# Index loads moved from the scalar queue to the sync queue, with the sync engine's per-chunk step and store lag rearranged

A Trainium2 kernel in raw Bass, reviewed for correctness before it was run.

## The reference

~~~python
import numpy as np
import jax
import jax.numpy as jnp
def _softmax(x, axis=-1):
    return jax.nn.softmax(x, axis=axis)
def _gelu(x):
    return jax.nn.gelu(x, approximate=True)
def _silu(x):
    return jax.nn.silu(x)
def _sigmoid(x):
    return jax.nn.sigmoid(x)
def _layernorm(x, axis=-1, eps=1e-05):
    m = jnp.mean(x, axis=axis, keepdims=True)
    v = jnp.var(x, axis=axis, keepdims=True)
    return (x - m) / jnp.sqrt(v + eps)
def _scatter_add(tgt, idx, src, axis=0):
    return tgt.at[idx].add(src)
def _segment_sum(src, seg, n):
    return jax.ops.segment_sum(src, seg, n)
kernel_name = 'mk_gnn_preln_d1_gnn_r32_a978c8'
def setup_inputs(seed: int=0):
    np.random.seed(seed)
    _w = jnp.asarray
    def _rec_inputs():
        import jax
        import jax.numpy as jnp
        _gk = jax.random.key(seed)
        x = -0.000202 + 1 * jax.random.normal(jax.random.fold_in(_gk, 1), (3125, 64), jnp.float32)
        src = jax.random.randint(jax.random.fold_in(_gk, 2), (100000,), 0, 3125, jnp.int32)
        dst = jnp.minimum((3125 * jax.random.uniform(jax.random.fold_in(_gk, 3), (100000,)) ** 2.0).astype(jnp.int32), 99999)
        _o = jnp.argsort(dst, stable=True)
        src = src[_o]
        dst = dst[_o]
        edge_attr_64 = -5.16925e-05 + 1.00005 * jax.random.normal(jax.random.fold_in(_gk, 11), (100000, 64), jnp.float32)
        return (x, src, dst, edge_attr_64)
    x, src, dst, edge_attr_64 = _rec_inputs()
    def _L0_gnn_setup():
        import jax, jax.numpy as jnp
        import numpy as np
        N = 3125
        E = 50000
        C = 64
        H = 64
        L = 4
        EPS_MSG = 1e-07
        LN_EPS = 1e-05
        def _layernorm(x, g, b):
            mu = jnp.mean(x, axis=-1, keepdims=True)
            var = jnp.mean(jnp.square(x - mu), axis=-1, keepdims=True)
            return (x - mu) * jax.lax.rsqrt(var + LN_EPS) * g + b
        def _genconv(h, edge_attr, src, dst, w1, b1, g1, bb1, w2, b2, t):
            msg = jax.nn.relu(h[src] + edge_attr) + EPS_MSG
            m = msg * t
            seg_max = jax.lax.stop_gradient(jax.ops.segment_max(m, dst, num_segments=N))
            ex = jnp.exp(m - seg_max[dst])
            denom = jax.ops.segment_sum(ex, dst, num_segments=N)
            alpha = ex / (denom[dst] + 1e-16)
            agg = jax.ops.segment_sum(msg * alpha, dst, num_segments=N)
            out = h + agg
            z = jax.nn.relu(_layernorm(out @ w1 + b1, g1, bb1))
            return z @ w2 + b2
        key = jax.random.key(seed)
        ks = jax.random.split(key, 16)
        s = 0.05
        return {'x': jax.random.normal(ks[0], (N, C), jnp.float32), 'edge_index': jax.random.randint(ks[1], (2, E), 0, N, jnp.int32), 'edge_attr': jax.random.normal(ks[2], (E, C), jnp.float32), 'enc_node_w': jax.random.normal(ks[3], (C, H), jnp.float32) * s, 'enc_node_b': jnp.zeros((H,), jnp.float32), 'enc_edge_w': jax.random.normal(ks[4], (C, H), jnp.float32) * s, 'enc_edge_b': jnp.zeros((H,), jnp.float32), 'ln_g': jnp.ones((L, H), jnp.float32), 'ln_b': jnp.zeros((L, H), jnp.float32), 'mlp1_w': jax.random.normal(ks[5], (L, H, 2 * H), jnp.float32) * s, 'mlp1_b': jnp.zeros((L, 2 * H), jnp.float32), 'mlp_ln_g': jnp.ones((L, 2 * H), jnp.float32), 'mlp_ln_b': jnp.zeros((L, 2 * H), jnp.float32), 'mlp2_w': jax.random.normal(ks[6], (L, 2 * H, H), jnp.float32) * s, 'mlp2_b': jnp.zeros((L, H), jnp.float32), 't': jnp.ones((L,), jnp.float32)}
    _L0_gnn_all = _L0_gnn_setup()
    _L0_gnn_in = {k: v for k, v in _L0_gnn_all.items() if k in ('enc_node_w', 'enc_node_b', 'enc_edge_w', 'enc_edge_b', 'ln_g', 'ln_b', 'mlp1_w', 'mlp1_b', 'mlp_ln_g', 'mlp_ln_b', 'mlp2_w', 'mlp2_b', 't')}
    del _L0_gnn_all
    return {'x': x, 'src': src, 'dst': dst, 'edge_attr_64': edge_attr_64, 'L0_gnn_enc_node_w': _L0_gnn_in['enc_node_w'], 'L0_gnn_enc_node_b': _L0_gnn_in['enc_node_b'], 'L0_gnn_enc_edge_w': _L0_gnn_in['enc_edge_w'], 'L0_gnn_enc_edge_b': _L0_gnn_in['enc_edge_b'], 'L0_gnn_ln_g': _L0_gnn_in['ln_g'], 'L0_gnn_ln_b': _L0_gnn_in['ln_b'], 'L0_gnn_mlp1_w': _L0_gnn_in['mlp1_w'], 'L0_gnn_mlp1_b': _L0_gnn_in['mlp1_b'], 'L0_gnn_mlp_ln_g': _L0_gnn_in['mlp_ln_g'], 'L0_gnn_mlp_ln_b': _L0_gnn_in['mlp_ln_b'], 'L0_gnn_mlp2_w': _L0_gnn_in['mlp2_w'], 'L0_gnn_mlp2_b': _L0_gnn_in['mlp2_b'], 'L0_gnn_t': _L0_gnn_in['t']}
def reference(x, src, dst, edge_attr_64, L0_gnn_enc_node_w, L0_gnn_enc_node_b, L0_gnn_enc_edge_w, L0_gnn_enc_edge_b, L0_gnn_ln_g, L0_gnn_ln_b, L0_gnn_mlp1_w, L0_gnn_mlp1_b, L0_gnn_mlp_ln_g, L0_gnn_mlp_ln_b, L0_gnn_mlp2_w, L0_gnn_mlp2_b, L0_gnn_t):
    import jax
    import jax.numpy as jnp
    def _L0_gnn_ref(x, edge_index, edge_attr, enc_node_w, enc_node_b, enc_edge_w, enc_edge_b, ln_g, ln_b, mlp1_w, mlp1_b, mlp_ln_g, mlp_ln_b, mlp2_w, mlp2_b, t):
        import jax, jax.numpy as jnp
        import numpy as np
        N = 3125
        E = 50000
        C = 64
        H = 64
        L = 4
        EPS_MSG = 1e-07
        LN_EPS = 1e-05
        def _layernorm(x, g, b):
            mu = jnp.mean(x, axis=-1, keepdims=True)
            var = jnp.mean(jnp.square(x - mu), axis=-1, keepdims=True)
            return (x - mu) * jax.lax.rsqrt(var + LN_EPS) * g + b
        def _genconv(h, edge_attr, src, dst, w1, b1, g1, bb1, w2, b2, t):
            msg = jax.nn.relu(h[src] + edge_attr) + EPS_MSG
            m = msg * t
            seg_max = jax.lax.stop_gradient(jax.ops.segment_max(m, dst, num_segments=N))
            ex = jnp.exp(m - seg_max[dst])
            denom = jax.ops.segment_sum(ex, dst, num_segments=N)
            alpha = ex / (denom[dst] + 1e-16)
            agg = jax.ops.segment_sum(msg * alpha, dst, num_segments=N)
            out = h + agg
            z = jax.nn.relu(_layernorm(out @ w1 + b1, g1, bb1))
            return z @ w2 + b2
        src, dst = (edge_index[0], edge_index[1])
        h = x @ enc_node_w + enc_node_b
        e = edge_attr @ enc_edge_w + enc_edge_b
        h = _genconv(h, e, src, dst, mlp1_w[0], mlp1_b[0], mlp_ln_g[0], mlp_ln_b[0], mlp2_w[0], mlp2_b[0], t[0])
        for i in range(1, L):
            z = jax.nn.relu(_layernorm(h, ln_g[i], ln_b[i]))
            h = h + _genconv(z, e, src, dst, mlp1_w[i], mlp1_b[i], mlp_ln_g[i], mlp_ln_b[i], mlp2_w[i], mlp2_b[i], t[i])
        return jax.nn.relu(_layernorm(h, ln_g[0], ln_b[0]))
    edge_index = jnp.stack([src, dst])
    h = jnp.maximum(_layernorm(x, axis=-1), 0.0)
    x = x + _L0_gnn_ref(h, edge_index, edge_attr_64, L0_gnn_enc_node_w, L0_gnn_enc_node_b, L0_gnn_enc_edge_w, L0_gnn_enc_edge_b, L0_gnn_ln_g, L0_gnn_ln_b, L0_gnn_mlp1_w, L0_gnn_mlp1_b, L0_gnn_mlp_ln_g, L0_gnn_mlp_ln_b, L0_gnn_mlp2_w, L0_gnn_mlp2_b, L0_gnn_t)
    return x
_drawn_inputs = setup_inputs
def setup_inputs(seed=0):
    import zlib
    import numpy as np
    out = dict(_drawn_inputs(seed))
    spreads = {'L0_gnn_enc_node_b': (0.0, 0.1),
     'L0_gnn_enc_edge_b': (0.0, 0.1),
     'L0_gnn_ln_g': (1.0, 0.2),
     'L0_gnn_ln_b': (0.0, 0.1),
     'L0_gnn_mlp1_b': (0.0, 0.1),
     'L0_gnn_mlp_ln_g': (1.0, 0.2),
     'L0_gnn_mlp_ln_b': (0.0, 0.1),
     'L0_gnn_mlp2_b': (0.0, 0.1),
     'L0_gnn_t': (1.0, 0.2)}
    factors = {}
    for name, (base, spread) in spreads.items():
        noise = np.random.default_rng([zlib.crc32(name.encode()), seed]).standard_normal(out[name].shape)
        drawn = base * np.exp(spread * noise) if base else spread * noise
        out[name] = jnp.asarray(drawn.astype(out[name].dtype))
    for name, factor in factors.items():
        out[name] = (out[name] * factor).astype(out[name].dtype)
    return out
~~~

## The kernel before

This version passed the check below.

Parts that the change does not touch are left out, as marked.

~~~python
import concourse.bass as bass
from concourse import mybir
from contextlib import ExitStack
F32 = mybir.dt.float32
BF16 = mybir.dt.bfloat16
I32 = mybir.dt.int32
U32 = mybir.dt.uint32
ALU = mybir.AluOpType
ACT = mybir.ActivationFunctionType
AX = mybir.AxisListType
N, H, E, L = 3125, 64, 100000, 4
H2 = 2 * H
MSG_EPS, DEN_EPS, LN_EPS = 1e-07, 1e-16, 1e-05
ROUND = 12582912.0
FAR = -1.0e30
P = 128
SUB = 4
CH = P * SUB
NCH = 98
HALF = NCH * CH
HALF_AT = E - HALF
assert HALF_AT <= HALF and NCH % 2 == 0
CUT_COL = (HALF_AT - 1) - (NCH - 1) * CH
assert 0 <= CUT_COL < CH
SW_SHIFT = HALF - HALF_AT
NP, NK = 125, 25
assert NP * NK == N
GW = 4
GROUPS = [(k, min(GW, NK - k)) for k in range(0, NK, GW)]
NG = len(GROUPS)
ECOLS = E // NP
HB = 10
NHB = ECOLS // HB
assert NHB % 2 == 0 and NHB * HB == ECOLS and NHB <= NCH - 4
SB = 500
NSB = E // SB
assert NSB * SB == E
EMPTY_ROW = 2 * HALF
PRE = 2
def program(nc, x, src, dst, attr, enc_w, enc_b, edge_w, edge_b, ln_g, ln_b, w1, b1, g1, bb1, w2, b2, t, out):
    ctx = ExitStack()
    with ctx:
        ctx.enter_context(nc.allow_non_contiguous_dma(reason="columns of parameters"))
        def sb(name, shape, dt=F32):
            return ctx.enter_context(nc.sbuf_tensor(name, shape, dt))
        def pb(name, shape, dt=F32):
            return ctx.enter_context(nc.psum_tensor(name, shape, dt))
        def sem(name):
            return ctx.enter_context(nc.semaphore(name))
        z_rows = nc.dram_tensor("z_rows", (N, H), F32, kind="Internal").ap()
        sw_rows = nc.dram_tensor("sw_rows", (2 * HALF + 1, 2 * H), F32, kind="Internal").ap()
        max_cols = nc.dram_tensor("max_cols", (H, HALF), F32, kind="Internal").ap()
        fall_rows = nc.dram_tensor("fall_rows", (2, HALF), BF16, kind="Internal").ap()
        rank_of = nc.dram_tensor("rank_of", (E,), I32, kind="Internal").ap()
        src_sorted = nc.dram_tensor("src_sorted", (E, 1), I32, kind="Internal").ap()
        dst_sorted = nc.dram_tensor("dst_sorted", (E, 1), I32, kind="Internal").ap()
        attr_sorted = nc.dram_tensor("attr_sorted", (E, H), F32, kind="Internal").ap()
# ... lines 58 to 80 left out
        lnb_now = sb("lnb_now", [NP, H])
        idx_in = [sb(f"idx_in{s}", [P, 2, SUB], I32) for s in range(2)]
        row_idx = sb("row_idx", [NP, NK], I32)
        has_edges = sb("has_edges", [NP, NK])
        seam_end = sb("seam_end", [1, 1], I32)
        seam_fall = sb("seam_fall", [H, 1])
        def two(name, shape, dt=F32):
            return [sb(f"{name}{s}", shape, dt) for s in range(2)]
        attr_in = two("attr_in", [P, SUB, 2, H])
        fall_in = two("fall_in", [2, CH], BF16)
        zsrc = two("zsrc", [P, SUB, 2, H])
        attr_t = two("attr_t", [P, CH])
        r = two("r", [P, CH])
# ... lines 94 to 96 left out
        M = two("M", [P, CH + 1])
        S = two("S", [P, CH])
        W = two("W", [P, CH])
        sw_out = two("sw_out", [P, 2, SUB, 2, H])
        seam_m = sb("seam_m", [H, 2])
        seam_x = sb("seam_x", [H, 1])
# ... lines 103 to 124 left out
        fall_sb = sb("fall_sb", [NCH, 2, CH], BF16)
        dst_cols = sb("dst_cols", [NP, ECOLS], I32)
        dst_f = sb("dst_f", [NP, ECOLS])
        hi_f = sb("hi_f", [NP, ECOLS])
        hi_b = sb("hi_b", [NP, ECOLS], BF16)
        lo_b = sb("lo_b", [NP, ECOLS], BF16)
        count_i = sb("count_i", [NP, NP], I32)
        count_b = sb("count_b", [NP, NP], BF16)
# ... lines 133 to 144 left out
        drop_flag = sb("drop_flag", [1, 1])
        unsorted_i = sb("unsorted_i", [1, 1], I32)
        node_i = sb("node_i", [NP, NK], I32)
        node_f = sb("node_f", [NP, NK])
# ... lines 149 to 158 left out
        rank_row = sb("rank_row", [1, SB], I32)
        rank_cols = sb("rank_cols", [NP, ECOLS], I32)
        src_cols = sb("src_cols", [NP, ECOLS], I32)
        move_attr = sb("move_attr", [NP, H])
        move_rank = sb("move_rank", [NP, 1], I32)
# ... lines 164 to 182 left out
        seam_known = sem("seam_known")
        order_step, order_tp, order_known = sem("order_step"), sem("order_tp"), sem("order_known")
        block_in, block_seen, rank_summed, rank_mm, rank_ready, rank_stored, rank_base, rank_base_mm = (
            sem(n) for n in ("block_in", "block_seen", "rank_summed", "rank_mm", "rank_ready", "rank_stored", "rank_base", "rank_base_mm"))
        cols_in, move_in, move_ready, moved, move_free, resorted_in = (
            sem(n) for n in ("cols_in", "move_in", "move_ready", "moved", "move_free", "resorted_in"))
        enc_in, enc_tp, enc_sb, enc_mm, enc_out = (sem(n) for n in ("enc_in", "enc_tp", "enc_sb", "enc_mm", "enc_out"))
        z_ready, z_stored = sem("z_ready"), sem("z_stored")
        layer_par = sem("layer_par")
        idx_loaded = [sem(f"idx_loaded{s}") for s in range(2)]
        loads = [sem(f"loads{s}") for s in range(2)]
        gathered = [sem(f"gathered{s}") for s in range(2)]
        m_stored = [sem(f"m_stored{s}") for s in range(2)]
        sw_stored = [sem(f"sw_stored{s}") for s in range(2)]
# ... lines 197 to 207 left out
        back_tp = sem("back_tp")
        back_sb = sem("back_sb")
        seam_in, seam_max, seam_exp, seam_done, seam_stored = (sem(n) for n in ("seam_in", "seam_max", "seam_exp", "seam_done", "seam_stored"))
        node_in = [sem(f"node_in{j}") for j in range(NG)]
        agg_done = sem("agg_done")
        node_tp = sem("node_tp")
        node_t_sb = sem("node_t_sb")
        y_mm = sem("y_mm")
        mv1_done = sem("mv1_done")
        sd1_done = sem("sd1_done")
        y_hat_done = sem("y_hat_done")
        hat_tp = sem("hat_tp")
        hid_done = sem("hid_done")
        o_mm = sem("o_mm")
        mv2_done = sem("mv2_done")
        sd2_done = sem("sd2_done")
        rs1_done, rs2_done, z_hat_done = sem("rs1_done"), sem("rs2_done"), sem("z_hat_done")
        out_ready, out_stored = sem("out_ready"), sem("out_stored")
        sp_passed, pool_passed, pe_passed, act_passed = (sem(f"{n}_passed") for n in ("sp", "pool", "pe", "act"))
        N_PAR = 2 + 9 + 4 + 2
        def done(turn):
            return turn + (1 + PRE)
        def value(engine, v):
            return v if isinstance(v, int) else engine.snap(v)
        def edge_rows(ap, h, first):
            return ap[bass.ds(first, CH), :].rearrange("(p t) c -> p t c", t=SUB)
        block = ctx.enter_context(nc.Block())
        @block.sync
        def _(sp):
            sp.dma_start(x_in[:, :, :], x.rearrange("(p k) c -> p k c", k=NK)).then_inc(x_loaded, 16)
            def load_windows(table, signal):
                for h in range(2):
                    first = h * HALF_AT
                    sp.dma_start(dst_win[:, h, 1:], table[first:first + HALF].rearrange("(q j) -> q j", j=CH)).then_inc(signal, 16)
                    tail = table[first:first + HALF - CH].rearrange("(q j) -> q j", j=CH)
                    sp.dma_start(dst_win[1:NCH, h, 0:1], tail[:, CH - 1:CH]).then_inc(signal, 16)
                sp.dma_start(seam_dst[:, :], table[HALF_AT - 1:HALF_AT + 1][None, :].to_broadcast([H, 2])).then_inc(signal, 16)
            load_windows(dst, dst_in)
            sp.dma_start(dst_cols[:, :], dst.rearrange("(p c) -> p c", c=ECOLS)).then_inc(cols_in, 16)
            sp.wait_ge(order_known, 1)
            unsorted = sp.value_load(unsorted_i[0:1, 0:1], min_val=0, max_val=1)
            with sp.If(unsorted != 0):
                sp.sem_inc(rank_stored, 16)
                for sweep in range(2):
                    with sp.Fori(0, NSB) as b:
                        turn = sp.snap(b + sweep * NSB)
                        sp.wait_ge(block_seen, turn + 1)
                        sp.sem_inc(sp_passed, 1)
                        sp.dma_start(dst_all[:, :], dst[bass.ds(b * SB, SB)][None, :].to_broadcast([NP, SB])).then_inc(block_in, 16)
                        if sweep:
                            sp.wait_ge(rank_ready, b + 1)
                            sp.sem_inc(sp_passed, 1)
                            sp.dma_start(rank_of[bass.ds(b * SB, SB)][None, :], rank_row[:, :]).then_inc(rank_stored, 16)
                sp.wait_ge(rank_stored, 16 * (NSB + 1))
                sp.dma_start(rank_cols[:, :], rank_of.rearrange("(p c) -> p c", c=ECOLS)).then_inc(cols_in, 16)
                sp.dma_start(src_cols[:, :], src.rearrange("(p c) -> p c", c=ECOLS)).then_inc(cols_in, 16)
                with sp.Fori(0, ECOLS) as c:
                    sp.wait_ge(move_free, c + 1)
                    sp.sem_inc(sp_passed, 1)
                    sp.dma_start(move_attr[:, :], attr.rearrange("(p c) h -> p c h", c=ECOLS)[:, bass.ds(c, 1), :].rearrange("p o h -> p (o h)")).then_inc(move_in, 16)
                sp.wait_ge(move_free, ECOLS + 1)
                load_windows(dst_sorted.rearrange("e o -> (e o)"), resorted_in)
            def load(first_edge, s):
                with sp.If(unsorted != 0):
                    for h in range(2):
                        sp.dma_start(attr_in[s][:, :, h, :], edge_rows(attr_sorted, h, first_edge + h * HALF_AT)).then_inc(loads[s], 16)
                with sp.Else():
                    for h in range(2):
                        sp.dma_start(attr_in[s][:, :, h, :], edge_rows(attr, h, first_edge + h * HALF_AT)).then_inc(loads[s], 16)
                sp.dma_start(fall_in[s][:, :], fall_rows[:, bass.ds(first_edge, CH)]).then_inc(loads[s], 16)
            def store_m(first_edge, s, g):
                sp.wait_ge(m_done, done(g))
                sp.sem_inc(sp_passed, 1)
                sp.dma_start(max_cols[:, bass.ds(first_edge, CH)], M[s][H:P, 1:CH + 1]).then_inc(m_stored[s], 16)
            def store_sw(first_edge, s, g):
                sp.wait_ge(back_sb, 2 * g + 2 * (1 + PRE))
                for h in range(2):
                    sp.dma_start(edge_rows(sw_rows, h, first_edge + h * HALF).rearrange("p t c -> p (t c)"),
                                 sw_out[s][:, h, :, :, :].rearrange("p t s c -> p (t s c)")).then_inc(sw_stored[s], 16)
            for s in range(2):
                sp.sem_inc(m_stored[s], 16)
                sp.sem_inc(sw_stored[s], 32)
            sp.wait_ge(z_ready, 1)
            sp.dma_start(z_rows.rearrange("(p k) c -> p k c", k=NK), z[:, :, :]).then_inc(z_stored, 16)
            sp.wait_ge(fall_ready, 1)
            for h in range(2):
                sp.dma_start(fall_rows[h, :].rearrange("(q j) -> q j", j=CH), fall_sb[:, h, :]).then_inc(fall_stored, 16)
            sp.dma_start(sw_rows[EMPTY_ROW:EMPTY_ROW + 1, :], zero_row[:, :]).then_inc(fall_stored, 16)
            sp.wait_ge(fall_stored, 48)
            for s in range(2):
                load(s * CH, s)
            def layer(l, seam_at):
                def step(first, g, s, load_at=None, sw=True):
                    at = first + 2 * CH if load_at is None else load_at
                    sp.wait_ge(attr_tp, done(g))
                    sp.sem_inc(sp_passed, 1)
                    load(at, s)
                    store_m(first, s, g)
                    if sw:
                        store_sw(first - 2 * CH, s, g - 2)
                g0 = value(sp, l * NCH)
                for c in range(2):
                    step(c * CH, g0 + c, c, sw=False)
                with sp.Fori(1, NCH // 2 - 1) as i:
                    first, g = sp.snap(i * (2 * CH)), sp.snap(g0 + i * 2)
                    for s in range(2):
                        step(first + s * CH, g + s, s)
                for c in range(NCH - 2, NCH):
                    step(c * CH, g0 + c, c % 2, load_at=(c % 2) * CH)
                for c in range(NCH - 2, NCH):
                    store_sw(c * CH, c % 2, g0 + c)
                if seam_at is None:
                    sp.wait_ge(seam_known, 1)
                    seam_at = sp.value_load(seam_end[0:1, 0:1], min_val=0, max_val=HALF - 1)
                q = value(sp, l * (NCH // 2))
                for s in range(2):
                    sp.wait_ge(sw_stored[s], q * 32 + 32 * (NCH // 2 + 1))
                    sp.wait_ge(m_stored[s], q * 16 + 16 * (NCH // 2 + 1))
                sp.sem_inc(sp_passed, 1)
                sp.dma_start(seam_m[:, 1:2], max_cols[:, bass.ds(seam_at, 1)]).then_inc(seam_in, 16)
                seam_row_ap = sw_rows[bass.ds(seam_at + HALF, 1), :].rearrange("o (s c) -> c (o s)", s=2)
                sp.dma_start(seam_sw1[:, :], seam_row_ap).then_inc(seam_in, 16)
                sp.wait_ge(seam_done, l + 1)
                sp.dma_start(sw_rows[bass.ds(seam_at + HALF, 1), :].rearrange("o (s c) -> c (o s)", s=2),
                             seam_sw[:, :]).then_inc(seam_stored, 16)
                sp.wait_ge(z_ready, l + 2)
                sp.dma_start(z_rows.rearrange("(p k) c -> p k c", k=NK), z[:, :, :]).then_inc(z_stored, 16)
                return seam_at
            seam_at = layer(0, None)
            with sp.Fori(1, L) as l:
                layer(l, seam_at)
            sp.wait_ge(z_stored, 16 * (L + 1))
            sp.wait_ge(out_ready, 1)
            sp.dma_start(out.rearrange("(p k) c -> p k c", k=NK), x_in[:, :, :]).then_inc(out_stored, 16)
            for s in range(2):
                sp.wait_ge(loads[s], 48 * (L * NCH // 2 + 1))
                sp.wait_ge(idx_loaded[s], 32 * (L * NCH // 2 + 1))
            sp.wait_ge(out_stored, 16)
        @block.gpsimd
        def _(pool):
# ... lines 348 to 359 left out
            pool.iota(count_i[:, :], pattern=[[1, NP]], base=0, channel_multiplier=0).then_inc(consts, 1)
            pool.wait_ge(order_known, 1)
            unsorted = pool.value_load(unsorted_i[0:1, 0:1], min_val=0, max_val=1)
            with pool.If(unsorted != 0):
                pool.sem_inc(move_free, 1)
                with pool.Fori(0, ECOLS) as c:
                    pool.wait_ge(move_in, c * 16 + 16)
                    pool.wait_ge(move_ready, c + 1)
                    pool.sem_inc(pool_passed, 1)
                    for table, rows in ((attr_sorted, move_attr), (src_sorted, move_src), (dst_sorted, move_dst)):
                        pool.indirect_dma_start(table, bass.IndirectOffsetOnAxis(move_rank[:, :].bitcast(U32), 0),
                                                rows[:, :], None).then_inc(moved, 16)
                    pool.wait_ge(moved, c * 48 + 48)
                    pool.sem_inc(move_free, 1)
            def layer(l):
                pool.wait_ge(z_stored, l * 16 + 16)
                pool.sem_inc(pool_passed, 1)
                with pool.Fori(0, NCH // 2) as i:
                    g, q = pool.snap(l * NCH + i * 2), pool.snap(l * (NCH // 2) + i)
                    for s in range(2):
                        pool.wait_ge(x_mm, done(g + (s - 2)))
                        pool.wait_ge(idx_loaded[s], q * 32 + 32)
                        pool.sem_inc(pool_passed, 1)
                        for h in range(2):
                            for t4 in range(SUB):
                                pool.indirect_dma_start(
                                    zsrc[s][:, t4, h, :], None, z_rows,
                                    bass.IndirectOffsetOnAxis(idx_in[s][:, h, t4:t4 + 1].bitcast(U32), 0)).then_inc(gathered[s], 16)
                pool.wait_ge(seam_stored, l * 16 + 16)
                pool.sem_inc(pool_passed, 1)
                for j, (k0, w) in enumerate(GROUPS):
                    for k in range(k0, k0 + w):
                        pool.indirect_dma_start(
                            node_sw[:, k, :, :].rearrange("p s c -> p (s c)"), None, sw_rows,
                            bass.IndirectOffsetOnAxis(row_idx[:, k:k + 1].bitcast(U32), 0)).then_inc(node_in[j], 16)
            layer(0)
            with pool.Fori(1, L) as l:
                layer(l)
        @block.scalar
        def _(act):
            def load_idx(first_edge, s):
                def load_from(table):
                    for h in range(2):
                        act.dma_start(idx_in[s][:, h, :], table[bass.ds(first_edge + h * HALF_AT, CH)].rearrange("(p t) -> p t", t=SUB)).then_inc(idx_loaded[s], 16)
                with act.If(unsorted != 0):
                    load_from(src_sorted.rearrange("e o -> (e o)"))
                with act.Else():
                    load_from(src)
            for h in range(2):
                rows = slice(h * H, h * H + H)
                act.dma_start(edge_b2[rows, :], edge_b[:, None]).then_inc(par_in, 16)
            act.dma_start(t_all[:, :], t[None, :].to_broadcast([P, L])).then_inc(par_in, 16)
            act.dma_start(enc_wb[0:H, :], enc_w).then_inc(par_in, 16)
            act.dma_start(enc_wb[H:H + 1, :], enc_b[None, :]).then_inc(par_in, 16)
            act.dma_start(w1b[0:H, :, :], w1.rearrange("l c n -> c l n")).then_inc(par_in, 16)
            act.dma_start(w1b[H:H + 1, :, :], b1[None, :, :]).then_inc(par_in, 16)
            act.dma_start(w2_all[:, :, :], w2.rearrange("l c n -> c l n")).then_inc(par_in, 16)
            act.dma_start(g1_all[:, :], g1.rearrange("l c -> c l")).then_inc(par_in, 16)
            act.dma_start(bb1_all[:, :], bb1.rearrange("l c -> c l")).then_inc(par_in, 16)
            for all_, dram in ((lng_all, ln_g), (lnb_all, ln_b)):
                act.dma_start(all_[:, 0:L - 1, :], dram[None, 1:L, :].to_broadcast([NP, L - 1, H])).then_inc(par_in, 16)
                act.dma_start(all_[:, L - 1:L, :], dram[None, 0:1, :].to_broadcast([NP, 1, H])).then_inc(par_in, 16)
            act.dma_start(b2_row[:, :, :], b2[None, :, :]).then_inc(par_in, 16)
            act.wait_ge(dve_consts, 1)
            for h in range(2):
                rows = slice(h * H, h * H + H)
                act.dma_start(edge_w2[rows, rows], edge_w).then_inc(par_in, 16)
            act.wait_ge(enc_in, 1)
            act.activation(scr2[:, :], scr[:, :], ACT.Sqrt, bias=eps_col[0:NP, :]).then_inc(enc_in, 1)
            for j, (k0, w) in enumerate(GROUPS):
                act.wait_ge(enc_tp, j + 1)
                if j >= 2:
                    act.wait_ge(enc_mm, j - 1)
                act.activation(node_t[j % 2][0:H, 0:w * NP], (pA, pH)[j % 2][0:H, 0:w * NP], ACT.Copy).then_inc(enc_sb, 1)
            act.wait_ge(order_known, 1)
            unsorted = act.value_load(unsorted_i[0:1, 0:1], min_val=0, max_val=1)
            with act.If(unsorted != 0):
                act.wait_ge(move_free, ECOLS + 1)
            for s in range(2):
                load_idx(s * CH, s)
            act.sem_inc(attr_sb, PRE)
            act.sem_inc(r_done, PRE)
            act.sem_inc(u_done, PRE)
            act.sem_inc(ex_done, PRE)
            act.sem_inc(back_sb, 2 * PRE)
            act.sem_inc(node_t_sb, PRE)
            act.sem_inc(sd1_done, PRE)
            act.sem_inc(hid_done, PRE)
            act.sem_inc(sd2_done, PRE)
            act.sem_inc(y_hat_done, PRE)
            act.sem_inc(z_hat_done, PRE)
            def layer(l):
                act.wait_ge(layer_par, l + 1)
                def messages(s, g, load_at):
                    act.wait_ge(attr_tp, done(g))
                    act.activation(attr_t[s][:, :], pA[:, :], ACT.Copy).then_inc(attr_sb, 1)
                    act.wait_ge(x_mm, done(g))
                    act.wait_ge(rex_done, done(g - 2))
                    act.sem_inc(act_passed, 1)
                    load_idx(load_at, s)
                    act.activation(r[s][:, :], pX[s][:, :], ACT.Relu, bias=edge_b2[:, :]).then_inc(r_done, 1)
                    act.wait_ge(r_done, done(g))
                    act.activation(du[s][:, 1, :], r[s][:, :], ACT.Copy, scale=t_now[:, 0:1]).then_inc(u_done, 1)
                def exps(s, g):
                    act.wait_ge(du_done, done(g))
                    act.activation(ex[s][:, :, :], du[s][:, :, :], ACT.Exp).then_inc(ex_done, 1)
                def copy_out(s, g, q):
                    act.wait_ge(sw_stored[s], q * 32 + 32)
                    for b in range(2):
                        act.wait_ge(back_tp, 2 * g + (2 * PRE + b + 1))
                        act.activation(sw_out[s][:, :, 2 * b:2 * b + 2, :, :].rearrange("p h t s c -> p (t s) h c"),
                                       pT[b][:, :].rearrange("p (a h c) -> p a h c", a=4, h=2), ACT.Copy).then_inc(back_sb, 1)
                def step(c, g, q, load_at, a=True, e=True, o=True):
                    if a:
                        messages((c + 1) % 2, g + (c + 1), load_at)
                    if o:
                        copy_out(c % 2, g + (c - 2), q + (c - 2) // 2)
                    if e:
                        exps(c % 2, g + c)
                g0, q0 = value(act, l * NCH), value(act, l * (NCH // 2))
                step(-1, g0, q0, 2 * CH, e=False, o=False)
                for c in range(2):
                    step(c, g0, q0, (c + 3) * CH, o=False)
                with act.Fori(1, NCH // 2 - 2) as i:
                    first, g, q = act.snap(i * (2 * CH)), act.snap(g0 + i * 2), act.snap(q0 + i)
                    for c in range(2):
                        step(c, g, q, first + (c + 3) * CH)
                for c in range(NCH - 4, NCH - 1):
                    step(c, g0, q0, (c + 3) % NCH * CH)
                step(NCH - 1, g0, q0, None, a=False)
                step(NCH, g0, q0, None, a=False, e=False)
                step(NCH + 1, g0, q0, None, a=False, e=False)
                act.wait_ge(seam_max, l + 1)
                act.activation(seam_e[:, :], seam_m[:, :], ACT.Exp).then_inc(seam_exp, 1)
                G0 = value(act, l * NG)
                def to_sb(j):
                    act.wait_ge(node_tp, done(G0 + j))
                    act.wait_ge(y_mm, done(G0 + (j - 2)))
                    w = GROUPS[j][1]
                    act.activation(node_t[j % 2][0:H, 0:w * NP], (pA, pH)[j % 2][0:H, 0:w * NP], ACT.Copy).then_inc(node_t_sb, 1)
                def deviation(j, mv, sd, ready, signal):
                    act.wait_ge(ready, done(G0 + j))
                    w = GROUPS[j][1]
                    act.activation(sd[j % 2][:, 0:w], mv[j % 2][:, 0:w, 1], ACT.Sqrt, bias=eps_col[0:NP, :]).then_inc(signal, 1)
                def norm1(j):
                    act.wait_ge(rs1_done, done(G0 + j))
                    act.wait_ge(hat_tp, done(G0 + (j - 2)))
                    for k in range(GROUPS[j][1]):
                        last = act.activation(y_hat[j % 2][:, k, :], pX[j % 2][0:NP, k * H2:(k + 1) * H2], ACT.Identity,
                                              bias=sh1[j % 2][:, k:k + 1], scale=rs1[j % 2][:, k:k + 1])
# ... lines 510 to 536 left out
            layer(0)
            with act.Fori(1, L) as l:
                layer(l)
        @block.tensor
        def _(pe):
# ... lines 542 to 544 left out
            pe.transpose(pT[0][0:1, 0:NCH], drop_col[:, :], ident[0:NCH, 0:NCH]).then_inc(order_tp, 1)
            pe.wait_ge(order_known, 1)
            unsorted = pe.value_load(unsorted_i[0:1, 0:1], min_val=0, max_val=1)
            with pe.If(unsorted != 0):
                pe.wait_ge(rank_base, 1)
                pe.matmul(pH[0:NP, 0:1], below[:, :], row_count[:, :], start=True, stop=True).then_inc(rank_base_mm, 1)
                with pe.Fori(0, NSB) as b:
                    pe.wait_ge(rank_summed, b + 1)
                    pe.matmul(pT[0][0:1, 0:SB], ones_col[:, :], rank_part[:, :], start=True, stop=True).then_inc(rank_mm, 1)
            pe.wait_ge(par_in, 16 * N_PAR)
            for j, (k0, w) in enumerate(GROUPS):
# ... lines 556 to 564 left out
                for k in range(w):
                    last = pe.matmul(pX[j % 2][0:NP, k * H:(k + 1) * H], node_t[j % 2][:, k * NP:(k + 1) * NP],
                                     enc_wb[:, :], start=True, stop=True)
                last.then_inc(enc_mm, 1)
            pe.sem_inc(attr_tp, PRE)
# ... lines 570 to 574 left out
            pe.sem_inc(o_mm, PRE)
            def layer(l, first_layer=False):
                pe.wait_ge(z_ready, l + 1)
                def front(s, g, q):
                    pe.wait_ge(loads[s], q * 48 + 48)
                    pe.wait_ge(d_done, done(g - 2))
                    pe.matmul(pR[s][:, :], half_sel[:, :], fall_in[s][:, :], start=True, stop=True)
                    for t4 in range(SUB):
                        last = pe.transpose(pA[:, t4:CH:SUB], attr_in[s][:, t4, :, :].rearrange("p h c -> p (h c)"), ident[:, :])
                    last.then_inc(attr_tp, 1)
                    pe.wait_ge(attr_sb, done(g))
                    pe.matmul(pX[s][:, :], edge_w2[:, :], attr_t[s][:, :], start=True, stop=False, skip_group_check=True)
                    pe.wait_ge(gathered[s], q * 128 + 128)
                    for t4 in range(SUB):
                        last = pe.matmul(pX[s][:, t4:CH:SUB], zsrc[s][:, t4, :, :].rearrange("p h c -> p (h c)"), ident[:, :],
                                         start=False, stop=(t4 == SUB - 1), skip_group_check=True)
                    last.then_inc(x_mm, 1)
                def back(s, g):
                    pe.wait_ge(sw_done, done(g))
                    for b in range(2):
                        pe.wait_ge(back_sb, 2 * g + (2 * PRE + b - 1))
                        for t4 in range(2 * b, 2 * b + 2):
                            for n, scanned in enumerate((S, W)):
                                at = ((t4 % 2) * 2 + n) * P
                                last = pe.transpose(pT[b][:, at:at + P], scanned[s][:, t4:CH:SUB], ident[:, :])
                        last.then_inc(back_tp, 1)
                def step(c, g, q, a=True, o=True):
                    if a:
                        front((c + 1) % 2, g + (c + 1), q + (c + 1) // 2)
                    if o:
                        back(c % 2, g + (c - 2))
                g0, q0 = value(pe, l * NCH), value(pe, l * (NCH // 2))
                for c in range(-1, 2):
                    step(c, g0, q0, o=False)
                i0 = 1
                if first_layer:
                    hist_mm = dict(skip_group_check=True)
                    pe.matmul(pH[0:NP, 0:NK], zeros_b[:, :], zeros_b[:, 0:NK], start=True, stop=False, **hist_mm)
                    i0 += NHB // 2
                    with pe.Fori(1, i0) as i:
                        g, q = pe.snap(g0 + i * 2), pe.snap(q0 + i)
                        for c in range(2):
                            step(c, g, q)
                            pe.wait_ge(hot_ready, i * 2 + (c - 1))
                            for col in range(HB):
                                last = pe.matmul(pH[0:NP, 0:NK], hot_hi[c][:, col, :], hot_lo[c][:, col, :],
                                                 start=False, stop=False, **hist_mm)
                            last.then_inc(hot_used, 1)
                    pe.matmul(pH[0:NP, 0:NK], zeros_b[:, :], zeros_b[:, 0:NK], start=False, stop=True,
                              **hist_mm).then_inc(hist_done, 1)
                    pe.wait_ge(cum_step, 1)
                    pe.matmul(pH[0:NP, 64:65], below[:, :], hist_sum[:, :], start=True, stop=True).then_inc(cum_mm, 1)
                    pe.wait_ge(cum_step, 2)
                    pe.transpose(pH[0:1, 128:128 + NP], seam_col[:, :], ident[0:NP, 0:NP]).then_inc(cum_mm, 1)
                with pe.Fori(i0, NCH // 2 - 1) as i:
                    g, q = pe.snap(g0 + i * 2), pe.snap(q0 + i)
                    for c in range(2):
                        step(c, g, q)
                step(NCH - 2, g0, q0)
                for c in range(NCH - 1, NCH + 2):
                    step(c, g0, q0, a=False)
                G0 = value(pe, l * NG)
                def first_half(j):
                    k0, w = GROUPS[j]
                    pe.wait_ge(agg_done, done(G0 + j))
                    pe.wait_ge(node_t_sb, done(G0 + (j - 2)))
                    pe.sem_inc(pe_passed, 1)
                    for k in range(w):
                        last = pe.transpose((pA, pH)[j % 2][0:H, k * NP:(k + 1) * NP], agg[j % 2][:, k, :], ident[0:NP, 0:NP])
# ... lines 644 to 646 left out
                    for k in range(w):
                        last = pe.matmul(pX[j % 2][0:NP, k * H2:(k + 1) * H2], node_t[j % 2][:, k * NP:(k + 1) * NP],
                                         w1_now[:, :], start=True, stop=True)
                    last.then_inc(y_mm, 1)
                def second_half(j):
                    k0, w = GROUPS[j]
                    pe.wait_ge(y_hat_done, done(G0 + j))
                    if j < 2:
                        pe.wait_ge(back_sb, 2 * g0 + 2 * (NCH + PRE))
                    else:
                        pe.wait_ge(hid_done, done(G0 + (j - 2)))
# ... lines 658 to 662 left out
                    for k in range(w):
                        at = pR[j % 2][0:NP, k * H:(k + 1) * H]
                        pe.matmul(at, hid_t[j % 2][:, k * NP:(k + 1) * NP], w2_now[:, :], start=True, stop=False)
                        last = pe.matmul(at, ones_row[:, :], b2_now[:, :], start=False, stop=True)
# ... lines 667 to 676 left out
        def _(dve):
# ... lines 678 to 701 left out
            dve.drain()
            v.tensor_copy(unsorted_i[:, :], drop_flag[:, :]).then_inc(order_known, 1)
            dve.wait_ge(order_known, 1)
            unsorted = dve.value_load(unsorted_i[0:1, 0:1], min_val=0, max_val=1)
            with dve.If(unsorted != 0):
# ... lines 707 to 751 left out
                with dve.Fori(0, ECOLS) as c:
                    dve.wait_ge(move_free, c + 1)
                    for to, table in ((move_rank, rank_cols), (move_src, src_cols), (move_dst, dst_cols)):
                        v.tensor_copy(to[:, :], table[:, bass.ds(c, 1)])
# ... lines 756 to 800 left out
            for counter in (m_done, d_done, du_done, rex_done, sw_done, agg_done, mv1_done, rs1_done, mv2_done, rs2_done):
                dve.sem_inc(counter, PRE)
            def layer(l, first_layer=False):
                one = bass.ds(l, 1)
                v.tensor_copy(t_now[:, :], t_all[:, one])
# ... lines 806 to 812 left out
                dve.drain().then_inc(layer_par, 1)
                def step(c, g, q, b=True, d=True):
                    s, s1 = c % 2, (c - 1) % 2
                    g_b, g_d = g + c, g + (c - 1)
# ... lines 817 to 897 left out
                last_s = (NCH - 1) % 2
                dve.wait_ge(sw_done, g0 + (NCH + PRE))
                dve.wait_ge(seam_in, l * 32 + 32)
                v.tensor_tensor(seam_m[:, 0:1], M[last_s][0:H, CUT_COL + 1:CUT_COL + 2], seam_fall[:, :], ALU.add)
# ... lines 902 to 983 left out
_INS = ['x', 'src', 'dst', 'edge_attr_64', 'L0_gnn_enc_node_w', 'L0_gnn_enc_node_b', 'L0_gnn_enc_edge_w', 'L0_gnn_enc_edge_b',
        'L0_gnn_ln_g', 'L0_gnn_ln_b', 'L0_gnn_mlp1_w', 'L0_gnn_mlp1_b', 'L0_gnn_mlp_ln_g', 'L0_gnn_mlp_ln_b',
        'L0_gnn_mlp2_w', 'L0_gnn_mlp2_b', 'L0_gnn_t']
def kernel(**inputs):
# ... lines 988 to 993 left out
    for name in _INS:
        a = _np.ascontiguousarray(inputs[name])
        arrays[f"in_{name}_dram"] = a
        args.append(nc.dram_tensor(f"in_{name}_dram", a.shape, _mybir.dt.from_np(a.dtype), kind="ExternalInput").ap())
    args.append(nc.dram_tensor("out_0_dram", (N, H), _mybir.dt.float32, kind="ExternalOutput").ap())
# ... lines 999 to 1002 left out
~~~

## The change

The change takes the loads of the gather indices off the scalar engine, so that in the layers it issues only activations and no DMAs, and lets the sync engine issue them as soon as the gathers of the same slot have finished. The stores of the softmax sums move from two chunks behind to three, so that the sync engine does not block on a late copy before it can issue the next loads. The scalar engine's main loop becomes one chunk pair longer, because its last trips no longer need a special load address.

~~~diff
--- before.py
+++ after.py
@@ -222,9 +222,9 @@
         mv2_done = sem("mv2_done")
         sd2_done = sem("sd2_done")
         rs1_done, rs2_done, z_hat_done = sem("rs1_done"), sem("rs2_done"), sem("z_hat_done")
         out_ready, out_stored = sem("out_ready"), sem("out_stored")
-        sp_passed, pool_passed, pe_passed, act_passed = (sem(f"{n}_passed") for n in ("sp", "pool", "pe", "act"))
+        sp_passed, pool_passed, pe_passed = (sem(f"{n}_passed") for n in ("sp", "pool", "pe"))
         N_PAR = 2 + 9 + 4 + 2
         def done(turn):
             return turn + (1 + PRE)
         def value(engine, v):
@@ -274,8 +274,16 @@
                 with sp.Else():
                     for h in range(2):
                         sp.dma_start(attr_in[s][:, :, h, :], edge_rows(attr, h, first_edge + h * HALF_AT)).then_inc(loads[s], 16)
                 sp.dma_start(fall_in[s][:, :], fall_rows[:, bass.ds(first_edge, CH)]).then_inc(loads[s], 16)
+            def load_idx(first_edge, s):
+                def load_from(table):
+                    for h in range(2):
+                        sp.dma_start(idx_in[s][:, h, :], table[bass.ds(first_edge + h * HALF_AT, CH)].rearrange("(p t) -> p t", t=SUB)).then_inc(idx_loaded[s], 16)
+                with sp.If(unsorted != 0):
+                    load_from(src_sorted.rearrange("e o -> (e o)"))
+                with sp.Else():
+                    load_from(src)
             def store_m(first_edge, s, g):
                 sp.wait_ge(m_done, done(g))
                 sp.sem_inc(sp_passed, 1)
                 sp.dma_start(max_cols[:, bass.ds(first_edge, CH)], M[s][H:P, 1:CH + 1]).then_inc(m_stored[s], 16)
@@ -286,8 +294,9 @@
                                  sw_out[s][:, h, :, :, :].rearrange("p t s c -> p (t s c)")).then_inc(sw_stored[s], 16)
             for s in range(2):
                 sp.sem_inc(m_stored[s], 16)
                 sp.sem_inc(sw_stored[s], 32)
+                load_idx(s * CH, s)
             sp.wait_ge(z_ready, 1)
             sp.dma_start(z_rows.rearrange("(p k) c -> p k c", k=NK), z[:, :, :]).then_inc(z_stored, 16)
             sp.wait_ge(fall_ready, 1)
             for h in range(2):
@@ -296,26 +305,29 @@
             sp.wait_ge(fall_stored, 48)
             for s in range(2):
                 load(s * CH, s)
             def layer(l, seam_at):
-                def step(first, g, s, load_at=None, sw=True):
+                def step(first, g, q, s, load_at=None, sw=True):
                     at = first + 2 * CH if load_at is None else load_at
+                    sp.wait_ge(gathered[s], q * 128 + 128)
+                    sp.sem_inc(sp_passed, 1)
+                    load_idx(at, s)
                     sp.wait_ge(attr_tp, done(g))
                     sp.sem_inc(sp_passed, 1)
                     load(at, s)
                     store_m(first, s, g)
                     if sw:
-                        store_sw(first - 2 * CH, s, g - 2)
-                g0 = value(sp, l * NCH)
-                for c in range(2):
-                    step(c * CH, g0 + c, c, sw=False)
-                with sp.Fori(1, NCH // 2 - 1) as i:
-                    first, g = sp.snap(i * (2 * CH)), sp.snap(g0 + i * 2)
+                        store_sw(first - 3 * CH, 1 - s, g - 3)
+                g0, q0 = value(sp, l * NCH), value(sp, l * (NCH // 2))
+                for c in range(4):
+                    step(c * CH, g0 + c, q0 + c // 2, c % 2, sw=c >= 3)
+                with sp.Fori(2, NCH // 2 - 1) as i:
+                    first, g, q = sp.snap(i * (2 * CH)), sp.snap(g0 + i * 2), sp.snap(q0 + i)
                     for s in range(2):
-                        step(first + s * CH, g + s, s)
+                        step(first + s * CH, g + s, q, s)
                 for c in range(NCH - 2, NCH):
-                    step(c * CH, g0 + c, c % 2, load_at=(c % 2) * CH)
-                for c in range(NCH - 2, NCH):
+                    step(c * CH, g0 + c, q0 + c // 2, c % 2, load_at=(c % 2) * CH)
+                for c in range(NCH - 3, NCH):
                     store_sw(c * CH, c % 2, g0 + c)
                 if seam_at is None:
                     sp.wait_ge(seam_known, 1)
                     seam_at = sp.value_load(seam_end[0:1, 0:1], min_val=0, max_val=HALF - 1)
@@ -396,16 +408,8 @@
             with pool.Fori(1, L) as l:
                 layer(l)
         @block.scalar
         def _(act):
-            def load_idx(first_edge, s):
-                def load_from(table):
-                    for h in range(2):
-                        act.dma_start(idx_in[s][:, h, :], table[bass.ds(first_edge + h * HALF_AT, CH)].rearrange("(p t) -> p t", t=SUB)).then_inc(idx_loaded[s], 16)
-                with act.If(unsorted != 0):
-                    load_from(src_sorted.rearrange("e o -> (e o)"))
-                with act.Else():
-                    load_from(src)
             for h in range(2):
                 rows = slice(h * H, h * H + H)
                 act.dma_start(edge_b2[rows, :], edge_b[:, None]).then_inc(par_in, 16)
             act.dma_start(t_all[:, :], t[None, :].to_broadcast([P, L])).then_inc(par_in, 16)
@@ -430,14 +434,8 @@
                 act.wait_ge(enc_tp, j + 1)
                 if j >= 2:
                     act.wait_ge(enc_mm, j - 1)
                 act.activation(node_t[j % 2][0:H, 0:w * NP], (pA, pH)[j % 2][0:H, 0:w * NP], ACT.Copy).then_inc(enc_sb, 1)
-            act.wait_ge(order_known, 1)
-            unsorted = act.value_load(unsorted_i[0:1, 0:1], min_val=0, max_val=1)
-            with act.If(unsorted != 0):
-                act.wait_ge(move_free, ECOLS + 1)
-            for s in range(2):
-                load_idx(s * CH, s)
             act.sem_inc(attr_sb, PRE)
             act.sem_inc(r_done, PRE)
             act.sem_inc(u_done, PRE)
             act.sem_inc(ex_done, PRE)
@@ -449,15 +447,13 @@
             act.sem_inc(y_hat_done, PRE)
             act.sem_inc(z_hat_done, PRE)
             def layer(l):
                 act.wait_ge(layer_par, l + 1)
-                def messages(s, g, load_at):
+                def messages(s, g):
                     act.wait_ge(attr_tp, done(g))
                     act.activation(attr_t[s][:, :], pA[:, :], ACT.Copy).then_inc(attr_sb, 1)
                     act.wait_ge(x_mm, done(g))
                     act.wait_ge(rex_done, done(g - 2))
-                    act.sem_inc(act_passed, 1)
-                    load_idx(load_at, s)
                     act.activation(r[s][:, :], pX[s][:, :], ACT.Relu, bias=edge_b2[:, :]).then_inc(r_done, 1)
                     act.wait_ge(r_done, done(g))
                     act.activation(du[s][:, 1, :], r[s][:, :], ACT.Copy, scale=t_now[:, 0:1]).then_inc(u_done, 1)
                 def exps(s, g):
@@ -468,28 +464,27 @@
                     for b in range(2):
                         act.wait_ge(back_tp, 2 * g + (2 * PRE + b + 1))
                         act.activation(sw_out[s][:, :, 2 * b:2 * b + 2, :, :].rearrange("p h t s c -> p (t s) h c"),
                                        pT[b][:, :].rearrange("p (a h c) -> p a h c", a=4, h=2), ACT.Copy).then_inc(back_sb, 1)
-                def step(c, g, q, load_at, a=True, e=True, o=True):
+                def step(c, g, q, a=True, e=True, o=True):
                     if a:
-                        messages((c + 1) % 2, g + (c + 1), load_at)
+                        messages((c + 1) % 2, g + (c + 1))
                     if o:
                         copy_out(c % 2, g + (c - 2), q + (c - 2) // 2)
                     if e:
                         exps(c % 2, g + c)
                 g0, q0 = value(act, l * NCH), value(act, l * (NCH // 2))
-                step(-1, g0, q0, 2 * CH, e=False, o=False)
+                step(-1, g0, q0, e=False, o=False)
                 for c in range(2):
-                    step(c, g0, q0, (c + 3) * CH, o=False)
-                with act.Fori(1, NCH // 2 - 2) as i:
-                    first, g, q = act.snap(i * (2 * CH)), act.snap(g0 + i * 2), act.snap(q0 + i)
+                    step(c, g0, q0, o=False)
+                with act.Fori(1, NCH // 2 - 1) as i:
+                    g, q = act.snap(g0 + i * 2), act.snap(q0 + i)
                     for c in range(2):
-                        step(c, g, q, first + (c + 3) * CH)
-                for c in range(NCH - 4, NCH - 1):
-                    step(c, g0, q0, (c + 3) % NCH * CH)
-                step(NCH - 1, g0, q0, None, a=False)
-                step(NCH, g0, q0, None, a=False, e=False)
-                step(NCH + 1, g0, q0, None, a=False, e=False)
+                        step(c, g, q)
+                step(NCH - 2, g0, q0)
+                step(NCH - 1, g0, q0, a=False)
+                step(NCH, g0, q0, a=False, e=False)
+                step(NCH + 1, g0, q0, a=False, e=False)
                 act.wait_ge(seam_max, l + 1)
                 act.activation(seam_e[:, :], seam_m[:, :], ACT.Exp).then_inc(seam_exp, 1)
                 G0 = value(act, l * NG)
                 def to_sb(j):
~~~

## The check

The check is the build for the chip, then a run in the instruction-level simulator with its race detector on. The run must end, and the outputs must be finite and agree with the reference within bounds. The ways it can end:

A. it passes
B. a data race: two accesses to the same memory (SBUF, PSUM or DRAM) that nothing orders, a PSUM bank conflict among them
C. a semaphore race: a wait that different increments can meet, or an increment or clear that is not ordered with a wait and can change what the wait sees
D. deadlock or hang: instructions wait on each other for ever, whether the build finds the cycle, the simulator stops, or the run times out
E. NaN or inf turns up in an output or on the way
F. wrong values: finite, but they differ from the reference by more than the check allows
G. a read of memory that was never written or still holds another tile's data, or an access out of bounds
H. the build refuses the kernel: no space, an operand or instruction that the hardware rules do not allow, or a check of the builder such as low-precision accumulation
I. the chip stops the program with an error

## The review, before the run

**idx_in[s] (highest risk).** The writer is now SP's `load_idx(at, s)` and the readers are Pool's eight indirect gathers per chunk.
- Before overwriting, SP waits on `gathered[s], q * 128 + 128`. Eight gathers of 16 give exactly 128 per use of a slot, so the wait requires all eight.
- Gathers for the next use cannot have started, because Pool needs `idx_loaded[s], q * 32 + 32`, which comes from this very load. No other increment can satisfy SP's wait.
- In the other direction, the next increments of `idx_loaded[s]` follow `gathered`, which follows Pool's own wait. Both semaphores are ordered on each side.
- PE also waits on `gathered[s]`. Pool's `x_mm` wait orders the next gather after it.

**Counts.** `idx_loaded[s]` gets 32 at start and 32 in each of 49 steps per layer. The end total is 32·(4·49+1), as the final wait asks. Load addresses: chunk c loads c+2, the loop ends at c=95 and loads 97, and chunks 96 and 97 load 0 and 1 for the next layer. With h=1 the last range ends at 49664+49824+512 = 100000, which is in bounds.

**Store lag.** Chunks 0 to 2 skip the store and c=3 stores chunk 0. The loop `Fori(2, NCH // 2 - 1)` covers c=4..95 and stores 1..92. Steps 96 and 97 store 93 and 94, and the tail stores 95..97. That is 98 stores, 49 per slot, matching the `sw_stored` waits. Slot `1 - s` is the parity of c−3. The smallest loop address is 4·CH−3·CH = CH, so nothing goes negative. The `back_sb` threshold 2(g−3)+6 is the value after both copies of that chunk, given the initial 4.

**Deadlock from the longer lag (least trusted place).** At scalar step c, `copy_out` of chunk c−2 waits for the store of c−4.
- That store is now issued in SP step c−1, after `gathered`, `attr_tp` and `m_done` of c−1.
- `m_done` of c−1 needs scalar messages of c−1 (scalar step c−2) and DVE step c−1.
- The scalar engine has already waited in step c for `rex_done` of c−1, which belongs to a later DVE step, so `m_done` is already there.
- Gather c−1 needs `x_mm` of c−3 and the indices loaded in SP step c−3.
- At the tail, `copy_out(96)` needs store 94 (SP step 97) and `copy_out(97)` needs store 95, which waits only for its own earlier copy. No cycle closes.
- The histogram pause on PE falls after front 82 has been issued, so DVE can finish step 81.

**Layer boundary.** SP issues the `z_rows` store before waiting on the next layer's first gather, and Pool waits on that store. The order is sound.

**Scalar loop.** `Fori(1, NCH // 2 - 1)` runs c=2..95, then 96, 97, 98 and 99. Messages cover 0..97, exps 0..97 and copies 0..97, each once.

**Lost ordering.** The old load tied Pool's next gather to the scalar engine's progress.
- `pX[s]` is still safe. PE's `start=True` matmul waits for `attr_sb` of the new chunk, which the scalar engine issues after its Relu on the old one.
- `zsrc` is held by Pool's own `x_mm` wait.
- Dropping the scalar `order_known` wait only releases priming increments earlier. `layer_par` still gates the layers.

**sw_out, M, attr_in.** Their guards are unchanged. `copy_out` still waits on `sw_stored[s], q * 32 + 32`, and the next store in that slot follows the copy.

**Sorted and unsorted branches.** SP holds `unsorted` and has passed `move_free` before its first index load, so `src_sorted` is complete if that branch runs.

**Build.** `act_passed` is gone, and no visible line uses it. A use in an omitted line, or register pressure from the two extra snapped values on SP, is the remaining doubt. The old scalar code snapped as many per layer. Numerics do not change.

Chances: A 91%, B 2%, C 2%, D 2%, E 0.5%, F 0.5%, G 0.5%, H 1%, I 0.5%.

Forecast: A

## The result

The version passed the check.

## Which parts matter

Each of these was run through the same check:

- the change without its part at lines 226 to 226 (from `sp_passed, pool_passed, pe_passed, act_passed = (sem(f"{n}_passed") fo`) of the kernel before: passed the check
- the change without its part at lines 400 to 439 (from `def load_idx(first_edge, s):`) of the kernel before: failed with a data race ("RaceCondition: Single-core race (core 0) / WRITE(idx_in0) without proper synchronization with prior op WRITE(idx_in0) that updates idx_loaded0 to 16, but this WRITE only waited on idx_loaded0 >= 0. Both are SDMA packets (numbered per (queue, engine) ring, over the whole run, in the order their producers registered them): prior is packets on HWDGE queue of SP (qSPDynamicHW) engines 0,1,2,3,4,5,6,7,8,9,10,11,12,13,14,15 (#7 on engine 0); current is packets on HWDGE queue of Activation (qActDynamicHW) engines 0,1,2,3,4,5,6,7,8,9,10,11,12,13,14,15 (#17 on en")

## Why

**Index buffer `idx_in[s]`.** SP is now its only writer and Pool its only reader.
- Before a reload SP runs `sp.wait_ge(gathered[s], q * 128 + 128)`. One use of a slot is 2·SUB = 8 gathers of 16, which is exactly 128.
- Pool cannot start the slot's next eight until `pool.wait_ge(idx_loaded[s], q * 32 + 32)` holds, and that needs this very reload. No later increment can therefore stand in for a missing one, in either direction.
- A wait for fewer than 128 would let SP overwrite indices while a gather still reads them (not run).

**One issuing engine.** The run without the part at lines 400 to 439 decides this. It puts back the scalar engine's startup loads, while `messages` still issues none.
- The detector reports "WRITE(idx_in0) without proper synchronization with prior op WRITE(idx_in0)". The prior packets are on SP's queue and the current ones on Activation's.
- The current write had "only waited on idx_loaded0 >= 0". Two queues wrote the same indices with nothing between them.
- By count, the duplicates would also have put 64 into `idx_loaded[s]` at startup instead of 32. Pool's wait for the second use of a slot would then no longer have depended on the reload.

**`zsrc[s]`.** The old reload came after `act.wait_ge(x_mm, done(g))`, so new indices already implied that PE had used the gathered rows. The new reload waits for that chunk's gathers and not for its `x_mm`. What now protects `zsrc` is Pool's own `pool.wait_ge(x_mm, done(g + (s - 2)))`. Without that line, the next gather could overwrite rows that PE is still reading (not run).

**Store lag.** `store_sw(first - 3 * CH, 1 - s, g - 3)` changes address, slot and turn together.
- Its wait comes to 2(g−3)+6. `back_sb` starts at 2·PRE = 4 and gains 2 per chunk, so it reaches that value only after both copies of chunk g−3.
- Head steps 0 to 2 skip the store, and step 3 stores chunk 0. The loop now starts at 2, so its lowest store address is CH. Starting at 1 would have given −CH (not run).
- The loop stores chunks 1 to 92, steps 96 and 97 store 93 and 94, and the tail stores 95 to 97. That makes 49 per slot.
- A tail left at `range(NCH - 2, NCH)` would have dropped chunk 95. In code order the scalar engine's `copy_out` of chunk 97 waits for 32·49 on `sw_stored[1]`, which includes 95's store. SP's `store_sw` of chunk 97 waits for that copy. Both would stop (counted, not run).

**No cycle from the longer lag.** In scalar step c, `copy_out` of chunk c−2 needs the store of c−4, which SP issues in its step c−1.
- That step waits for `gathered`, `attr_tp` and `m_done` of chunk c−1, and for the copy of c−4.
- The scalar engine had done its messages for c−1 in step c−2 and the copy of c−4 in step c−2 as well. None of what SP waits for lies behind the blocked copy in the lines shown.

**Startup and end.** SP passes `order_known` and, if unsorted, `move_free, ECOLS + 1` before its first `load_idx`, so `src_sorted` is complete. Each slot receives 32 at startup and 32 in each of 49 steps per layer. The final wait `32 * (L * NCH // 2 + 1)` asks for just that.

**Declaration of `act_passed`.** The version without the part at line 226 also passed, so removing the semaphore plays no part in correctness.

**Not settled.** The store lag, the `gathered` wait and the scalar loop bounds were not left out in separate runs. They rest on the full pass and on the counts above. The printed `setup_inputs` sorts `dst`, so the sorted branch is the one to expect; the unsorted branch rests on reading alone. Apart from their priming by PRE, `m_done` and `rex_done` are raised in DVE lines that are left out.

## On a chip

The pass says nothing about whether the move saves time. The Trainium skill's page "DMA: Bandwidth & Descriptors" says that DMAs from SP and ACT run on the same 16 engines, so the choice of issuer by itself changes sequencer issue time and not DMA bandwidth. The reload also waits on a different event now, and no timing of either version is shown.

## The review in hindsight

The forecast was right. The deciding step was the pairing on `idx_in[s]`: "Eight gathers of 16 give exactly 128 per use of a slot", followed by the check that Pool's next gathers need "this very load". The left-out run bears on this buffer's writers: with a second startup writer the same buffer races. It does not test the pairing of gathers and reloads.

The least trusted place, the longer store lag, was worked through chunk by chunk and held. Its remark that `rex_done` of c−1 "belongs to a later DVE step" rests on DVE lines that are left out, so it is an inference that the pass does not separately prove.

The doubt over `act_passed` is closed by the build of the full change.

## What to carry to other kernels

When a DMA load moves to another engine's queue, remove every old issue of it, startup loads included, and check that the new issuer waits for every reader of the buffer. Then list the orderings that the old issuer's waits supplied in passing, and find the line that still supplies each one. When a store's lag changes, recount the head, the loop start and the tail until every chunk is stored exactly once per slot. The Trainium skill's page "DMA: Bandwidth & Descriptors" adds that only the full semaphore count means all data has landed, so each wait must demand the whole sum for its slot.
